# A change to a kernel

A Trainium2 kernel in raw Bass. Each change is traced through the code before it is run; then its result is given, and at the end why.

## The inputs

The reference program's inputs, by name, type and shape:

~~~text
x: float32 [8, 256, 160]
ctx_768: float32 [8, 512, 96]
L0_xattn_Wq: float32 [160, 160]
L0_xattn_Wk: float32 [96, 160]
L0_xattn_Wv: float32 [96, 160]
L0_xattn_Wq_ca: float32 [4, 160]
L0_xattn_Wk_ca: float32 [96, 160]
L0_xattn_Wv_ca: float32 [96, 160]
L0_xattn_Wout: float32 [160, 160]
L0_xattn_b_out: float32 [160]
L1_xattn_g1: float32 [160]
L1_xattn_be1: float32 [160]
L1_xattn_wq1: float32 [160, 1280]
L1_xattn_wk1: float32 [160, 1280]
L1_xattn_wv1: float32 [160, 1280]
L1_xattn_wo1: float32 [1280, 160]
L1_xattn_bo1: float32 [160]
L1_xattn_g2: float32 [160]
L1_xattn_be2: float32 [160]
L1_xattn_wq2: float32 [160, 1280]
L1_xattn_wk2: float32 [96, 1280]
L1_xattn_wv2: float32 [96, 1280]
L1_xattn_wo2: float32 [1280, 160]
L1_xattn_bo2: float32 [160]
L1_xattn_g3: float32 [160]
L1_xattn_be3: float32 [160]
L1_xattn_w_ff1: float32 [160, 1280]
L1_xattn_b_ff1: float32 [1280]
L1_xattn_w_ff2: float32 [640, 160]
L1_xattn_b_ff2: float32 [160]
~~~

## The kernel

This version passes the check below. Parts that the changes do not touch are left out, as marked.

~~~python
import math
from contextlib import ExitStack
import numpy as np
import concourse.bass as bass
from concourse import mybir
F32 = mybir.dt.float32
F32R = mybir.dt.float32r
BF16 = mybir.dt.bfloat16
F16 = mybir.dt.float16
ACT = mybir.ActivationFunctionType
ALU = mybir.AluOpType
AX = mybir.AxisListType
P = 128
NB, SEQ, HID = 8, 256, 160
QT = SEQ // P
NT = NB * QT
HA, HB = P, HID - P
REP = P // HB
CTX, CDIM = 512, 96
HEADS, DH = 20, 64
# ... lines 21 to 25 left out
DV = DH + 1
# ... lines 27 to 30 left out
class Ring:
# ... lines 32 to 36 left out
    def count(self, kind, period, pos, which=None):
# ... lines 38 to 50 left out
    def read(self, kind, period, key):
        return self.count(kind, period, self.keys[kind].index(key) + 1, False)
# ... lines 53 to 60 left out
        for before in self.BEFORE[kind]:
# ... lines 62 to 80 left out
def load_stacked(engine, out, w, semaphore):
    engine.dma_start(out, w[HA:HID, :][None, :, :].to_broadcast([REP, HB, w.shape[1]])).then_inc(semaphore, 16)
VECTORS = 5
def load_vectors(engine, g, be, bo, gain, shift, bo_row, semaphore):
    for out, v in ((gain, g), (shift, be)):
        column = v.rearrange("(p a) -> p a", a=1)
        engine.dma_start(out[:, 0:1], column[0:HA, :]).then_inc(semaphore, 16)
        load_stacked(engine, out[:, 1:2], column, semaphore)
    engine.dma_start(bo_row[:, :], bo.rearrange("(a n) -> a n", a=1).to_broadcast([P, HID])).then_inc(semaphore, 16)
class SelfWeights:
    PIECES = (("q", "a"), ("q", "b"), ("k", "a"), ("k", "b"), ("v", "a"), ("v", "b"), ("o", "a"))
    def __init__(self, nc, stack, dram):
        def sb(what, shape, dt):
            return stack.enter_context(nc.sbuf_tensor(f"sw_{what}", shape, dt))
# ... lines 95 to 106 left out
    def allocate_raw(self, stack):
        raw = stack.enter_context(self.nc.sbuf_tensor("sw_raw", [P, 2 * INNER], F32))
# ... lines 109 to 115 left out
    def load_pair(self, engine, n):
# ... lines 117 to 121 left out
        engine.dma_start(self.raw["a"], d["w" + "qkv"[n]][0:HA, :]).then_inc(self.loaded[0], 16)
        load_stacked(engine, self.raw["b"], d["w" + "qkv"[n]], self.loaded[1])
    def operands(self, n):
# ... lines 125 to 129 left out
        high, low, stacked = (t[:, :] for t in {"q": self.q, "k": self.k, "v": self.v}[w])
        return (raw, high, low, rows) if part == "a" else (raw, stacked, stacked, rows)
    def high(self, engine, n):
# ... lines 133 to 135 left out
        self.nc.scalar.copy(high, raw).then_inc(self.rounded, 1)
    def low(self, engine, n):
        engine.wait_ge(self.rounded, n + 1)
        raw, high, low, rows = self.operands(n)
        self.nc.gpsimd.tensor_tensor(low[rows], raw[rows], high[rows], ALU.subtract).then_inc(self.split, 1)
        engine.wait_ge(self.split, n + 1)
class CrossWeights:
    PIECES = 4
    def __init__(self, nc, stack, dram):
        def sb(what, shape, dt=F32R):
            return stack.enter_context(nc.sbuf_tensor(f"cw_{what}", shape, dt, side="right"))
# ... lines 147 to 157 left out
    def allocate_raw(self, stack):
        self.raw = [stack.enter_context(self.nc.sbuf_tensor(f"cw_raw{i}", [P, INNER], F32)) for i in range(2)]
    def load(self, engine):
        d = self.dram
        engine.dma_start(self.raw[0][:, :], d["wq"][0:HA, :]).then_inc(self.loaded[0], 16)
# ... lines 163 to 168 left out
    def split_piece(self, engine, n):
        rows = (slice(0, P), slice(0, P), slice(0, CDIM), slice(0, CDIM))[n]
        low_rows = slice(P // 2, P) if n == 1 else rows
        high = (self.q[0], self.q[2], self.k[0], self.v[0])[n]
        low = (self.q[1], self.q[2], self.k[1], self.v[1])[n]
# ... lines 174 to 178 left out
        self.nc.gpsimd.tensor_tensor(low[low_rows, :], raw[low_rows, :], high[low_rows, :], ALU.subtract).then_inc(self.split, 1)
        engine.wait_ge(self.split, n + 1)
class LateRaw:
    def __init__(self, nc, stack, dram):
        self.dram = dram
        raw = stack.enter_context(nc.sbuf_tensor("lr_raw", [P, 4 * DFF], F32, side="right"))
        self.wo_h = stack.enter_context(nc.sbuf_tensor("lr_wo_h", [P, NCH, HID], BF16, side="right"))
        self.wo_l = stack.enter_context(nc.sbuf_tensor("lr_wo_l", [P, NCH, HID], F16, side="right"))
        self.gain, self.shift = (stack.enter_context(nc.sbuf_tensor(f"lr_{what}", [P, 2], F32, side="right")) for what in ("gain", "shift"))
        self.b1_col = stack.enter_context(nc.sbuf_tensor("lr_b1_col", [P, 2 * DFF // P], F32, side="right"))
# ... lines 189 to 196 left out
    def load_first(self, engine):
        w1 = self.dram["w1"]
        engine.dma_start(self.first_a, w1[0:HA, :]).then_inc(self.loaded, 16)
# ... lines 200 to 205 left out
def attention(nc, name, cross, x, ident, ctx_dram, weights, background):
# ... lines 207 to 210 left out
    MAX, MT, SCORE, WEIGH = 2, 3, 4, 5
    KEPT = 4
    def kept(parity, p):
        return (p + PAIRS % KEPT * parity) % KEPT
    SCALE = float(DH) ** -0.5
# ... lines 216 to 221 left out
    def extras(kind, s):
        out = []
        has_prev, has_nxt, has_cur = kind != "first", kind in ("first", "steady"), kind != "tail"
        if has_prev and s in (2, 3, 5):
            out.append(("ot", "prev", (s + 3) // 2))
        if cross and has_nxt and s == 4:
            out.append(("ctx", "nxt", 0))
        if has_nxt and s == 4:
            out.append(("ln", "nxt", 0))
        if has_prev and s in (6, 7):
            out.append(("out", "prev", s - 6))
        if has_cur and s in (8, 9):
            out.append(("ot", "cur", s - 8))
        out += [("v", "nxt", v) for v in (VALUES[0].get(s, ()) if has_nxt else ())]
        out += [("v", "cur", v) for v in (VALUES[1].get(s, ()) if has_cur else ())]
        return out
    def items(kind, s):
        cur, more = kind != "tail", extras(kind, s)
        last = ROUNDS - 1
        out = []
        if (s >= MT and cur) or (s < MT and kind != "first"):
            out.append((0, ("mt", s)))
# ... lines 244 to 261 left out
    ring = Ring(all_keys, NB, ("mt",))
    PRE = sum(key[1] == "pre" for key in ring.keys["first"])
    def projected_by(kind, s, period):
        key = ("kproj" if cross else "proj", (s - MAX) % PAIRS)
        if s >= MAX:
            return ring.read(kind, period, key)
        return ring.read("last", NB - 1, key) if kind == "tail" else ring.read("steady", period - 1, key)
    def before(s, d, cur, prev):
        if s >= d:
            return cur and (cur, s - d)
        return prev and (prev, s - d + PAIRS)
    stack = ExitStack()
    with stack:
        def sb(what, shape, dt):
            return stack.enter_context(nc.sbuf_tensor(f"{name}_{what}", shape, dt))
        def bank(what, n=1):
            return stack.enter_context(nc.psum_tensor(f"{name}_{what}", [P, n * 512], F32))
        def sem(what):
            return stack.enter_context(nc.semaphore(f"{name}_{what}"))
        wq, wk, wv = weights.q, weights.k, weights.v
        wo_h, wo_l = (background.wo_h, background.wo_l) if cross else (weights.wo_h, weights.wo_l)
        gain, shift, bo_row = weights.gain, weights.shift, weights.bo_row
# ... lines 284 to 289 stand in the diff
        ident_b = sb("ident_b", [P, P], BF16)
        xn = sb("xn", [P, QT, 2, P], F32)
        stats = sb("stats", [P, QT, 6], F32)
        mean_var = sb("mean_var", [P, QT, 2], F32)
        var_eps = sb("var_eps", [P, QT], F32)
        rstd = sb("rstd", [P, QT], F32)
        ln_t = sb("ln_t", [P, 2, SEQ], F32)
        ln_h = [sb(f"ln_h{i}", [P, 2, SEQ], F32R) for i in range(2)]
# ... lines 298 to 318 left out
        score_bank = bank("score", 2)
# ... lines 320 to 327 left out
        filled = sem("filled")
        emptied = sem("emptied")
        shifted = sem("shifted")
        stats_ready = sem("stats_ready")
# ... lines 332 to 339 stand in the diff
        max_filled = sem("max_filled")
        max_read = sem("max_read")
        max_hi = sem("max_hi")
        max_split = sem("max_split")
# ... lines 344 to 367 left out
            background.load_first(sp)
        @block.gpsimd
        def _(pool):
            def inverse_root(b):
# ... lines 372 to 378 stand in the diff
                pool.wait_ge(wo_hi, 1)
                nc.gpsimd.tensor_tensor(wo_l[:, :, :], background.wo, wo_h[:, :, :], ALU.subtract).then_inc(wo_split, 1)
            def split_maxima(batch, p):
                b, _ = batch
# ... lines 383 to 387 left out
            def slot(kind, s, cur, prev, nxt):
                if s == 2 and nxt is not None:
                    inverse_root(nxt[0])
                if s == 4 and prev is not None:
                    rows = x[:, bass.ds(prev[0] * QT, QT), :]
                    nc.gpsimd.tensor_tensor(rows, rows, bo_row[:, None, :].to_broadcast([P, QT, HID]), ALU.add).then_inc(x_bo_ready, 1)
                for r in range(ROUNDS):
                    if r == ROUNDS - 1 and (work := before(s, MAX, cur, prev)) is not None:
                        split_maxima(*work)
                    if (work := before(s, SCORE, cur, prev)) is not None:
                        (b, _), p = work
# ... lines 399 to 402 left out
                                                whole.bitcast(BF16)[:, 1::2], ALU.subtract).then_inc(probs_split, 1)
                if kind == "first":
                    if not cross and s < background.PIECES:
                        background.split_piece(pool, s)
# ... lines 407 to 412 stand in the diff
            nc.gpsimd.memset(minus[:, :], -1.0)
            nc.gpsimd.tensor_copy(ident_b[:, :], ident[:, :])
            nc.gpsimd.memset(maxima[:, :, :, :, :], 0.0)
            for i in range(2):
                ins = nc.gpsimd.memset(v_h[i][:, :, :, DH:DV], 1.0)
            ins.then_inc(consts, 1)
            periods(pool, slot)
        @block.scalar
        def _(act):
            def ln_transposed(kind, period, key, b):
                act.wait_ge(filled, ring.number(kind, period, key) + 1)
                bank_ = shared[ring.bank(kind, key)]
# ... lines 425 to 430 stand in the diff
                if what == "ln":
                    ln_transposed(kind, period, key, b)
                    return
                if what == "out":
                    return
                act.wait_ge(filled, ring.number(kind, period, key) + 1)
                bank_ = shared[ring.bank(kind, key)]
                if what == "ctx":
                    nc.scalar.copy(ctx_h[parity][:, :], bank_[0:CDIM, :]).then_inc(ctx_hi, 1)
                elif what == "v":
                    t, n = VU[i]
                    at, width = VN[n]
                    nc.scalar.copy(v_h[parity][:, t, at // DH:(at + width) // DH, 0:DH],
                                   bank_[:, 0:width].rearrange("p (h d) -> p h d", d=DH)).then_inc(v_hi, 1)
                elif what == "ot":
                    nc.scalar.copy(attn_th[:, 2 * i:2 * i + 2, :],
                                   bank_[:, :].rearrange("p (k q) -> p k q", k=2)).then_inc(attn_hi, 1)
            def projected(kind, s, cur, key):
                b, parity = cur
                act.wait_ge(filled, ring.number(kind, b, key) + 1)
                after(act, scored, b * RB + (s - KEPT + 1) * ROUNDS)
                at, width = (SEQ, KD) if key[0] == "kproj" else (0, SEQ if cross else SEQ + KD)
                nc.scalar.copy(qk_h[:, kept(parity, s), at:at + width], shared[ring.bank(kind, key)][:, 0:width]).then_inc(qk_hi, 1)
            def turn_shift(kind, period, key, work):
                act.wait_ge(filled, ring.number(kind, period, key) + 1)
                nc.scalar.copy(turned[:, work[1] % 2, :], shared[ring.bank(kind, key)][:, 0:SEQ]).then_inc(shifted, 1)
            def slot(kind, s, cur, prev, nxt):
                period = cur[0] if cur is not None else NB
                for r in range(ROUNDS):
                    if (work := before(s, SCORE, cur, prev)) is not None:
                        (b, _), p = work
                        n = p * ROUNDS + r
                        act.wait_ge(scored, b * RB + n + 1)
                        after(act, pv_done, b * PAIRS + p - 1)
                        nc.scalar.activation(probs[:, n % PR, :, :].rearrange("p j k -> p (j k)"), score_bank[:, :], ACT.Exp,
                                             scale=SCALE).then_inc(exped, 1)
# ... lines 467 to 478 stand in the diff
        @block.vector
        def _(dve):
            def statistics(b):
                for t in range(QT):
                    nc.vector.bn_stats(stats[:, t, :], x[:, b * QT + t, :]).then_inc(stats_ready, 1)
                dve.wait_ge(stats_ready, b * QT + QT)
                nc.vector.tensor_copy(stats_seen[:, :], stats[:, :, 0])
# ... lines 486 to 514 stand in the diff
                                            ALU.subtract).then_inc(emptied, 1)
                elif what == "v":
                    t, n = VU[i]
                    at, width = VN[n]
# ... lines 519 to 528 left out
                elif what == "out":
                    dve.wait_ge(x_bo_ready, b + 1)
                    dve.wait_ge(filled, ring.number(kind, period, key) + 1)
                    row = x[:, b * QT + i, :]
                    nc.vector.tensor_tensor(row, bank_[:, 0:HID], row, ALU.add).then_inc(emptied, 1)
            def projected(kind, s, cur, key):
# ... lines 535 to 538 left out
                nc.vector.tensor_tensor(qk_l[:, kept(parity, s), at:at + width], shared[ring.bank(kind, key)][:, 0:width],
                                        qk_h[:, kept(parity, s), at:at + width], ALU.subtract).then_inc(emptied, 1)
            def slot(kind, s, cur, prev, nxt):
                period = cur[0] if cur is not None else NB
                for r in range(ROUNDS):
                    if (work := before(s, MAX, cur, prev)) is not None:
                        (b, _), p = work
                        dve.wait_ge(max_filled, b * RB + p * ROUNDS + r + 1)
                        if cross:
                            out, scores = top[:, p % 2, r, :], max_bank[:, :].rearrange("p (j k) -> p j k", j=2)
                        else:
# ... lines 550 to 557 stand in the diff
                        if key[0] in ("proj", "kproj"):
                            projected(kind, s, cur, key)
                        else:
                            extra(kind, period, key, {"cur": cur, "prev": prev, "nxt": nxt}[key[1]])
                if s == 1 and nxt is not None:
                    statistics(nxt[0])
                if (work := before(s, WEIGH, cur, prev)) is not None:
                    (b, parity), p = work
                    dve.wait_ge(pv_done, b * PAIRS + p + 1)
                    sums = pv_bank[:, 0:4 * DV].rearrange("p (g d) -> p g d", d=DV)
                    nc.vector.reciprocal(recip[:, :], sums[:, :, DH]).then_inc(recip_ready, 1)
                    dve.wait_ge(recip_ready, b * PAIRS + p + 1)
                    out = attn[:, :, kept(parity, p), :].rearrange("p t (h d) -> p h t d", h=2)
                    nc.vector.tensor_tensor(out, pv_bank[:, 0:4 * DV].rearrange("p (h t d) -> p h t d", h=2, t=QT)[:, :, :, 0:DH],
# ... lines 572 to 578 stand in the diff
            periods(dve, slot)
        @block.tensor
        def _(pe):
            def claim(kind, period, key):
                by_vector, by_scalar = ring.free(kind, period, key)
                after(pe, emptied, by_vector)
                after(pe, shifted, by_scalar)
                return shared[ring.bank(kind, key)]
            def extra(kind, period, key, batch):
                b, parity = batch
                what, _, i = key
                h, low = ln_h[parity], ln_l[parity]
# ... lines 591 to 595 left out
                elif what == "ln":
                    pe.wait_ge(xn_ready, b + 1)
                    bank_ = claim(kind, period, key)
                    for c in range(2):
                        for t in range(QT):
                            mm = nc.tensor.transpose(bank_[:, c * SEQ + t * P:c * SEQ + (t + 1) * P], xn[:, t, c, :], ident[:, :])
                elif what == "v":
# ... lines 603 to 606 left out
                    if cross:
                        if i == 0:
                            pe.wait_ge(emptied, ring.read(kind, period, ("ctx", key[1], 0)))
                        passes = [(ctx_h[parity][:, tok], wv[0][:, col]), (ctx_l[parity][:, tok], wv[0][:, col]),
                                  (ctx_h[parity][:, tok], wv[1][:, col])]
                    else:
                        if i == 0:
                            pe.wait_ge(ln_ready, b + 1)
                        passes = [(h[:, 0, tok], wv[0][:, col]), (low[:, tok], wv[0][:, col]),
# ... lines 616 to 625 left out
                elif what == "out":
                    bank_ = claim(kind, period, key)
                    if i == 0:
                        pe.wait_ge(emptied, ring.read(kind, period, ("ot", "prev", 4)))
# ... lines 630 to 635 left out
            def queries(out, h, low, w, col):
                for n, (lhs, rhs) in enumerate(((w[0], h[:, 0, :]), (w[0], low[:, :]), (w[1], h[:, 0, :]), (w[2], h[:, 1, :]))):
                    mm = nc.tensor.matmul(out, lhs[:, col], rhs, start=n == 0, stop=n == 3)
                return mm
            def project(kind, s, cur, key):
# ... lines 641 to 647 left out
                else:
                    if s == 0:
                        pe.wait_ge(ln_ready, b + 1)
                    mm = queries(bank_[:, 0:SEQ], ln_h[parity], ln_l[parity], wq, col)
                    if not cross:
                        mm = queries(bank_[:, SEQ:2 * SEQ], ln_h[parity], ln_l[parity], wk, col)
                mm.then_inc(filled, 1)
            def find_max(kind, s, r, work, period):
                (b, parity), p = work
# ... lines 657 to 670 left out
            def less_max(r, work):
                (b, parity), p = work
# ... lines 673 to 675 left out
                for j, half in enumerate(HALF):
                    nc.tensor.matmul(score_bank[:, j * 512:(j + 1) * 512].rearrange("p (c q) -> p c q", c=2), minus[half, :],
                                     turned[half, p % 2, None, :].to_broadcast([DH, 2, SEQ]), start=True, stop=False)
            def score(r, work):
                (b, parity), p = work
                at = kept(parity, p)
                for c in range(2):
                    keys = slice(SEQ + (2 * r + c) * P, SEQ + (2 * r + c + 1) * P)
                    for m, (ks, qs) in enumerate(((qk_h, qk_h), (qk_h, qk_l), (qk_l, qk_h))):
                        for j, half in enumerate(HALF):
                            mm = nc.tensor.matmul(score_bank[:, j * 512 + c * SEQ:j * 512 + (c + 1) * SEQ], ks[half, at, keys],
                                                  qs[half, at, 0:SEQ], start=False, stop=c == 1 and m == 2)
                mm.then_inc(scored, 1)
            def weigh(kind, s, group, work):
                (b, parity), p = work
                j, t = group // QT, group % QT
                if group == 0:
                    pe.wait_ge(probs_split, b * RB + (p + 1) * ROUNDS)
                    after(pe, attn_ready, b * PAIRS + p)
                    if p == 0:
                        pe.wait_ge(emptied, ring.read(kind, b, ("v", "cur", len(VU) - 1)))
# ... lines 697 to 707 left out
                    mm.then_inc(pv_done, 1)
            def slot(kind, s, cur, prev, nxt):
                period = cur[0] if cur is not None else NB
# ... lines 711 to 720 stand in the diff
                        if key[0] == "mt":
                            (b, _), p = before(s, MT, cur, prev)
                            bank_ = claim(kind, period, key)
# ... lines 724 to 728 left out
                        elif key[0] == "weigh":
                            weigh(kind, s, key[1], before(s, WEIGH, cur, prev))
                        elif key[0] in ("proj", "kproj"):
                            project(kind, s, cur, key)
                        else:
                            extra(kind, period, key, {"cur": cur, "prev": prev, "nxt": nxt}[key[1]])
                if cross and kind == "first" and s == PAIRS - 1:
                    pe.wait_ge(wo_split, 1)
            for key in ring.keys["first"][:PRE]:
# ... lines 738 to 740 left out
def feed_forward(nc, x, ident, w2, raw, out_dram):
    name = "ff"
    FCH = DFF // P
    stack = ExitStack()
    with stack:
        def sb(what, shape, dt):
            return stack.enter_context(nc.sbuf_tensor(f"{name}_{what}", shape, dt))
        def bank(what):
            return stack.enter_context(nc.psum_tensor(f"{name}_{what}", [P, 512], F32))
        def sem(what):
            return stack.enter_context(nc.semaphore(f"{name}_{what}"))
# ... lines 752 to 758 left out
        low_rows = sb("low_rows", [P, 1], F32)
        stats_seen = sb("stats_seen", [P, QT], F32)
        xn = sb("xn", [P, QT, 2, P], F32)
        stats = sb("stats", [P, QT, 6], F32)
        mean_var = sb("mean_var", [P, QT, 2], F32)
        var_eps = sb("var_eps", [P, QT], F32)
        rstd = sb("rstd", [P, QT], F32)
        ln_t = sb("ln_t", [P, 2, SEQ], F32)
        ln_h = [sb(f"ln_h{i}", [P, 2, SEQ], F32R) for i in range(2)]
# ... lines 768 to 784 left out
        rstd_ready = sem("rstd_ready")
        xn_ready = sem("xn_ready")
        turned = sem("turned")
        ln_hi = sem("ln_hi")
        ln_ready = sem("ln_ready")
# ... lines 790 to 808 left out
        def _(sp):
            sp.dma_start(raw_2[:, :, :], w2.rearrange("(k p) n -> p k n", p=P)).then_inc(second, 16)
            def period(cur, prev, nxt, third):
                if prev is None:
                    return
                b, parity = prev
# ... lines 815 to 820 left out
        def _(pool):
            def inverse_root(b):
                pool.wait_ge(var_ready, b + 1)
                nc.gpsimd.tensor_tensor(var_eps[:, :], mean_var[:, :, 1], eps[:, :], ALU.add).then_inc(var_eps_ready, 1)
                pool.wait_ge(var_eps_ready, b + 1)
                nc.gpsimd.tensor_tensor(rstd[:, :], var_eps[:, :], half_neg[:, :], ALU.pow).then_inc(rstd_ready, 1)
            def low(b, parity, j):
# ... lines 828 to 830 left out
            def period(cur, prev, nxt, third):
                if prev is not None:
                    b = prev[0]
                    rows = x[:, bass.ds(b * QT, QT), :]
                    nc.gpsimd.tensor_tensor(rows, rows, b2_row[:, None, :].to_broadcast([P, QT, HID]), ALU.add).then_inc(x_b2_ready, 1)
# ... lines 836 to 849 left out
        def _(act):
            def ln_transposed(b, parity):
                act.wait_ge(turned, b + 1)
                after(act, ln_ready, b)
                for c in range(2):
                    nc.scalar.activation(ln_t[:, c, :], ln_bank[:, c * SEQ:(c + 1) * SEQ], ACT.Identity,
                                         bias=shift[:, c:c + 1], scale=gain[:, c:c + 1]).then_inc(ln_hi, 1)
                act.wait_ge(ln_hi, b * 3 + 2)
                nc.scalar.copy(ln_h[parity][:, :, :], ln_t[:, :, :]).then_inc(ln_hi, 1)
            def gate(b, j):
                act.wait_ge(hid_filled, b * FCH + j + 1)
                nc.scalar.activation(gated[:, j, :], hid_bank[j][:, SEQ:2 * SEQ], ACT.Gelu_apprx_tanh,
                                     bias=b1_col[:, FCH + j:FCH + j + 1]).then_inc(gelu_ready, 1)
            def high(b, parity, j):
                act.wait_ge(hid_ready, b * FCH + j + 1)
                nc.scalar.copy(hid_h[parity][:, j, :], hid[:, j, :]).then_inc(hid_hi, 1)
# ... lines 866 to 876 left out
            nc.scalar.copy(w1_h[:, :], raw_1a[:, :]).then_inc(rounded, 1)
            nc.scalar.copy(w1_s[:, :], raw_1b[:, :]).then_inc(rounded, 1)
# ... lines 879 to 881 left out
        def _(dve):
            half = slice(P // 2, P)
            def statistics(b):
# ... lines 885 to 888 left out
                for t in range(QT):
                    ins = nc.vector.bn_aggr(mean_var[:, t, :], stats[:, t, :])
                ins.then_inc(var_ready, 1)
            def normalise(b):
                dve.wait_ge(rstd_ready, b + 1)
                after(dve, turned, b)
                for t in range(QT):
                    row = x[:, b * QT + t, :]
                    nc.vector.tensor_scalar(xn[:, t, 0, :], row[:, 0:HA], mean_var[:, t, 0:1], rstd[:, t:t + 1],
                                            ALU.subtract, ALU.mult)
                    ins = nc.vector.tensor_scalar(xn[:, t, 1, :].rearrange("p (r f) -> p r f", r=REP),
                                                  row[:, None, HA:HID].to_broadcast([P, REP, HB]),
                                                  mean_var[:, t, 0:1], rstd[:, t:t + 1], ALU.subtract, ALU.mult)
                ins.then_inc(xn_ready, 1)
            def ln_parts(b, parity):
                h, low = ln_h[parity], ln_l[parity]
                dve.wait_ge(ln_hi, b * 3 + 3)
                nc.vector.tensor_tensor(low[:, :], ln_t[:, 0, :], h[:, 0, :], ALU.subtract)
                nc.vector.scalar_tensor_tensor(h[:, 1, :], h[:, 1, :], low_rows[:, 0:1], ln_t[:, 1, :],
                                               ALU.mult, ALU.add).then_inc(ln_ready, 1)
            def result(b, t):
                dve.wait_ge(x_b2_ready, b + 1)
                dve.wait_ge(out_filled, b * QT + t + 1)
                row = x[:, b * QT + t, :]
                nc.vector.tensor_tensor(row, out_bank[t][:, 0:HID], row, ALU.add).then_inc(part_ready, 1)
                dve.wait_ge(part_ready, b * QT + t + 1)
                nc.vector.tensor_tensor(row, out_bank[t][:, HID:2 * HID], row, ALU.add).then_inc(y_ready, 1)
            def period(cur, prev, nxt, third):
                for j in range(FCH):
                    if cur is not None:
# ... lines 919 to 921 left out
                        nc.vector.scalar_tensor_tensor(hid[:, j, :], hid_bank[j][:, 0:SEQ], b1_col[:, j:j + 1],
                                                       gated[:, j, :], ALU.add, ALU.mult).then_inc(hid_ready, 1)
# ... lines 924 to 948 left out
        def _(pe):
            def turn(b):
                pe.wait_ge(xn_ready, b + 1)
# ... lines 952 to 956 left out
            def hidden(b, parity, j):
                after(pe, hid_ready, (b - 1) * FCH + j + 1)
                h, low = ln_h[parity], ln_l[parity]
# ... lines 960 to 979 left out
            def period(cur, prev, nxt, third):
                for j in range(FCH):
                    if cur is not None:
                        if j == 0:
                            pe.wait_ge(ln_ready, cur[0] + 1)
# ... lines 985 to 992 left out
AH, AD, APAD = 8, 20, 32
APAIRS = AH // 2
TOK = 4
# ... lines 996 to 1024 left out
class Order:
# ... lines 1026 to 1037 left out
    def read(self, key):
        n = self.place[key]
        return n + 1 - self.by_scalar[n]
# ... lines 1041 to 1047 left out
def adapter(nc, x, x_dram, const, ident_tile, shapes, ctx_dram, l0, self_weights):
# ... lines 1049 to 1052 left out
    MAX, MT, SCORE, WEIGH = 2, 3, 4, 5
    KEPT = 4
# ... lines 1055 to 1057 left out
    SCALE = float(AD) ** -0.5
# ... lines 1059 to 1066 left out
    def items(g):
        out = []
        def add(step, what, offset, *n):
# ... lines 1070 to 1113 left out
    with stack:
        def sb(what, shape, dt):
            return stack.enter_context(nc.sbuf_tensor(f"{name}_{what}", shape, dt))
        def bank(what, n=1):
            return stack.enter_context(nc.psum_tensor(f"{name}_{what}", [P, n * 512], F32))
        def sem(what):
            return stack.enter_context(nc.semaphore(f"{name}_{what}"))
# ... lines 1121 to 1212 left out
        emptied = sem("emptied")
# ... lines 1214 to 1247 left out
        def _(sp):
            def rows(b):
                sp.dma_start(ctx_rows[b % 2][:, :, :], ctx_dram[b, :, :].rearrange("(t p) c -> p t c", p=P)).then_inc(rows_in[b % 2], 16)
            def last_columns(b):
                for t in range(QT):
                    sp.dma_start(x_last[b % 2][:, t, :].rearrange("p (r f) -> p r f", r=REP),
                                 x_dram[b, t * P:(t + 1) * P, None, HA:HID].to_broadcast([P, REP, HB])).then_inc(last_in[b % 2], 16)
# ... lines 1255 to 1259 left out
            sp.dma_start(raw_q[:, 1, :], w_last[None, :, :].to_broadcast([REP, HB, HID])).then_inc(proj_in, 16)
# ... lines 1261 to 1263 left out
            sp.dma_start(raw_qca[:, HID:].rearrange("p (r f) -> p r f", r=REP - 1),
                         l0["Wq_ca"][:, None, HA:HID].to_broadcast([TOK, REP - 1, HB])).then_inc(first_in, 16)
            sp.dma_start(raw_kca, l0["Wk_ca"]).then_inc(branch_in, 16)
            for b in range(NB):
                sp.dma_start(c_rep[:, b, :], ctx_dram[b, KEYS:CTX, :][None, :, :].to_broadcast([3 * AH, TOK, CDIM])).then_inc(tokens_in, 16)
# ... lines 1269 to 1288 left out
        def _(pool):
# ... lines 1290 to 1308 left out
            def mask_tokens(b):
                after(pool, q_scored, (b - 1) * 2)
                nc.gpsimd.tensor_tensor(c_m[b % 2][0:3 * HT, :, :], c_s[:, b, None, :].to_broadcast([3 * HT, AH, CDIM]),
                                        const["ht_mask"][0:3 * HT, :, None].to_broadcast([3 * HT, AH, CDIM]),
                                        ALU.mult).then_inc(cm_ready, 1)
            def slot(g):
# ... lines 1315 to 1318 left out
                if (b := batch(g, 8)) is not None:
# ... lines 1320 to 1322 left out
                    nc.gpsimd.tensor_tensor(rows, rows, bo_row[:, None, :].to_broadcast([P, QT, HID]), ALU.add).then_inc(x_bo_ready, 1)
# ... lines 1324 to 1338 left out
                if g in PIECE:
                    pool.wait_ge(probs_split, issued(g, SCORE))
# ... lines 1341 to 1345 left out
        def _(act):
# ... lines 1347 to 1349 left out
            nc.scalar.copy(thrice(wk_h, slice(0, CDIM)), once(raw_k[:, :])).then_inc(rounded, 1)
            act.wait_ge(zeroed, 3)
            nc.scalar.copy(thrice(wq_h, whole), once(raw_q[:, 0, :])).then_inc(rounded, 1)
            nc.scalar.copy(thrice(wq_s, whole), once(raw_q[:, 1, :])).then_inc(rounded, 1)
            def extra(key):
# ... lines 1355 to 1360 left out
                if what == "mt":
                    for half in HALF:
                        row = slice(half.start, half.start + 1)
                        ins = nc.scalar.copy(q_s[row, b % KEPT, :], bank_[row, 0:SEQ])
                    ins.then_inc(turned, 1)
                elif what == "q":
                    nc.scalar.copy(q_t[:, :], bank_[:, 0:SEQ]).then_inc(qk_hi, 1)
                elif what == "k":
                    nc.scalar.copy(k_t[:, :], bank_[:, 0:KEYS]).then_inc(qk_hi, 1)
                elif what == "x":
                    nc.scalar.copy(x_h[j][:, :, :], bank_[:, :].rearrange("p (c q) -> p c q", c=2)).then_inc(x_hi, 1)
                elif what == "ctx":
                    nc.scalar.copy(ctx_h[j][0:CDIM, :], bank_[0:CDIM, :]).then_inc(ctx_hi, 1)
                elif what == "v":
                    for c in range(2):
                        ins = nc.scalar.copy(v_h[j][:, 2 * key[2] + c, :, 0:AD], bank_[:, c * SEQ:(c + 1) * SEQ].rearrange(
                            "p (h d) -> p h d", d=APAD)[:, :, 0:AD])
                    ins.then_inc(v_hi, 1)
                elif what == "ot":
                    nc.scalar.copy(attn_th[:, :], bank_[:, 0:SEQ])
                    nc.scalar.copy(attn_tb[0:HB, :], bank_[0:HB, SEQ:2 * SEQ]).then_inc(attn_hi, 1)
                elif what == "rows":
                    after(act, q_scored, (b - 1) * 2)
                    nc.scalar.copy(r_s[j][0:3 * HT, :], bank_[0:3 * HT, 0:SEQ]).then_inc(r_hi, 1)
                elif what == "d1":
                    nc.scalar.copy(hs1_t[:, 0, :], bank_[:, 0:CDIM])
                    nc.scalar.copy(hs1_t[0:HB, 1, :], bank_[0:HB, CDIM:2 * CDIM]).then_inc(turned, 1)
                elif what == "e1":
                    rows = slice(b % 4 * HT, (b % 4 + 1) * HT)
                    nc.scalar.copy(p2_t[rows, :], bank_[0:HT, 0:CDIM]).then_inc(turned, 1)
                elif what == "e3":
                    nc.scalar.copy(branch[:, j, 0, :], bank_[0:CDIM, 0:HID]).then_inc(branch_hi, 1)
            def slot(g):
                for step in range(ROUNDS):
                    if (p := pair(g, SCORE)) is not None:
                        n = p * ROUNDS + step
                        if n == 0:
                            act.wait_ge(emptied, order.read(("vo",)))
                        act.wait_ge(scored, n + 1)
                        after(act, pv_done, p - 1)
                        nc.scalar.activation(probs[:, n % PR, :, :].rearrange("p j k -> p (j k)"), score_bank[:, :], ACT.Exp,
                                             scale=SCALE).then_inc(exped, 1)
                    for at, key in items(g):
                        if at != step or key[0] in SETUP or key[0] in ("weigh", "top", "qw"):
                            continue
                        if key[0] == "s2":
                            act.wait_ge(emptied, order.read(("d2", key[1])))
                            nc.scalar.activation(p2[:, :, :], s2[:, :, :], ACT.Exp, scale=SCALE).then_inc(exp2, 1)
                        elif key[0] == "xv":
                            if key[1] > 0:
                                act.wait_ge(filled, order.filled(("qw", key[1] - 1)))
                            nc.scalar.copy(xv_h[:, :, :, 0:AD], tokens(key[1])).then_inc(xv_hi, 1)
                        elif key[0] == "qs":
# ... lines 1414 to 1417 left out
                            nc.scalar.activation(probs_q[:, t, 0:AH * CDIM].rearrange("p (j k) -> p j k", j=2),
                                                 score_bank[:, :].rearrange("p (j k) -> p j k", j=2)[:, :, 0:APAIRS * CDIM],
                                                 ACT.Exp, scale=SCALE).then_inc(q_exped, 1)
# ... lines 1421 to 1430 left out
            pad_heads(nc.scalar.copy, wk_pad, raw_kca).then_inc(padded, 1)
            act.wait_ge(out_in, OUT_LOADS * 16)
            act.wait_ge(zeroed, 8)
            nc.scalar.copy(wv_h[:, :, 0:AD], raw_v[:, :].rearrange("p (h d) -> p h d", d=AD)).then_inc(rounded, 1)
# ... lines 1435 to 1439 left out
        def _(dve):
# ... lines 1441 to 1454 left out
            def extra(key):
# ... lines 1456 to 1473 left out
                elif what == "v":
                    dve.wait_ge(v_hi, b * 2 + key[2] + 1)
                    for c in range(2):
                        ins = nc.vector.tensor_tensor(v_l[j][:, 2 * key[2] + c, :, :], bank_[:, c * SEQ:(c + 1) * SEQ].rearrange(
# ... lines 1478 to 1483 left out
                elif what == "out":
# ... lines 1485 to 1487 left out
                    row = x[:, b * QT + t, :]
# ... lines 1489 to 1523 left out
            def set_up(key):
# ... lines 1525 to 1535 left out
                elif what == "g2":
                    for c, rows in enumerate((P, HB)):
                        ins = nc.vector.tensor_copy(g2[0:rows, c, :, :].rearrange("p b (h t) -> p b h t", t=TOK),
                                                    bank_[0:rows, c * SEQ:(c + 1) * SEQ].rearrange("p (h b t) -> p b h t", h=AH, b=NB))
                    ins.then_inc(emptied, 1)
                elif what == "vt":
                    for c, rows in enumerate((P, HB)):
                        mask = const["feature_a" if c == 0 else "feature_b"]
                        ins = nc.vector.tensor_tensor(v2_t[0:rows, c, :].rearrange("p (b h t) -> p b h t", b=NB, h=AH),
# ... lines 1545 to 1549 left out
            def diagonal():
                dve.wait_ge(emptied, order.read(("wt",)))
                dve.wait_ge(zeroed, 6)
                for c, m in enumerate(("feature_a", "feature_b")):
                    for r in range(3):
                        ins = nc.vector.tensor_tensor(diag[:, c, r, :].rearrange("p (h t) -> p h t", t=TOK),
# ... lines 1556 to 1617 left out
        def _(pe):
# ... lines 1619 to 1624 left out
            def extra(key):
# ... lines 1626 to 1645 left out
                elif what == "v":
# ... lines 1647 to 1649 left out
                    for c in range(2):
                        t = key[2] * 2 + c
                        tok, out = slice(t * P, (t + 1) * P), bank_[:, c * SEQ:(c + 1) * SEQ]
                        high, low = (w[:, :, :].rearrange("p h d -> p (h d)") for w in (wv_h, wv_l))
# ... lines 1654 to 1783 left out
            def score(g, step, p):
                at, n = p % KEPT, p * ROUNDS + step
                if step == 0:
                    pe.wait_ge(turned, order.turned(("mt", p)))
                    after(pe, q_exped, extra_fills(g, 4))
                after(pe, exped, n)
                for c in range(2):
                    for j, half in enumerate(HALF):
                        mm = nc.tensor.matmul(score_bank[:, j * 512 + c * SEQ:j * 512 + (c + 1) * SEQ],
                                              k_s[half, at, (2 * step + c) * P:(2 * step + c + 1) * P], q_s[half, at, :],
                                              start=True, stop=True)
                mm.then_inc(scored, 1)
# ... lines 1796 to 1889 left out
                def sb(what, shape, dt=F32):
                    return adapter_stack.enter_context(nc.sbuf_tensor(what, shape, dt))
# ... lines 1892 to 1912 left out
~~~

## The check

Each version is built for the chip and then run in the instruction-level simulator with its race detector on. The run must end, and the outputs must be finite and agree with the reference within bounds. A version can fail by a data race, a semaphore race, a deadlock, NaN or inf, wrong values, a read of memory that it has not written, or a refusal by the build. The simulator fills memory that was never written with NaN and refuses most reads of bytes that still belong to an earlier tile.

## Change 1, to the kernel above

~~~diff
--- before.py
+++ after.py
@@ -284,6 +284,10 @@
         if not cross:
             background.allocate_raw(stack)
         half_neg = sb("half_neg", [P, QT], F32)
+        neg = sb("neg", [P, QT], F32)
+        neg_mean = sb("neg_mean", [P, QT], F32)
+        offset = sb("offset", [P, QT], F32)
+        low_rows = sb("low_rows", [P, 1], F32)
         eps = sb("eps", [P, QT], F32)
         stats_seen = sb("stats_seen", [P, QT], F32)
         minus = sb("minus", [P, P], BF16)
@@ -332,8 +336,10 @@
         var_ready = sem("var_ready")
         var_eps_ready = sem("var_eps_ready")
         rstd_ready = sem("rstd_ready")
+        offset_ready = sem("offset_ready")
         xn_ready = sem("xn_ready")
         lnt_ready = sem("lnt_ready")
+        ln_hi = sem("ln_hi")
         ln_ready = sem("ln_ready")
         v_hi = sem("v_hi")
         qk_hi = sem("qk_hi")
@@ -372,7 +378,10 @@
                 pool.wait_ge(var_ready, b + 1)
                 nc.gpsimd.tensor_tensor(var_eps[:, :], mean_var[:, :, 1], eps[:, :], ALU.add).then_inc(var_eps_ready, 1)
                 pool.wait_ge(var_eps_ready, b + 1)
+                nc.gpsimd.tensor_tensor(neg_mean[:, :], mean_var[:, :, 0], neg[:, :], ALU.mult)
                 nc.gpsimd.tensor_tensor(rstd[:, :], var_eps[:, :], half_neg[:, :], ALU.pow).then_inc(rstd_ready, 1)
+                pool.wait_ge(rstd_ready, b + 1)
+                nc.gpsimd.tensor_tensor(offset[:, :], neg_mean[:, :], rstd[:, :], ALU.mult).then_inc(offset_ready, 1)
             def split_wo():
                 pool.wait_ge(background.wo_in, 16)
                 nc.gpsimd.tensor_copy(wo_h[:, :, :], background.wo).then_inc(wo_hi, 1)
@@ -407,6 +416,7 @@
                     if cross and s == 2:
                         split_wo()
             nc.gpsimd.memset(half_neg[:, :], -0.5)
+            nc.gpsimd.memset(neg[:, :], -1.0)
             nc.gpsimd.memset(eps[:, :], EPS).then_inc(filler, 1)
             pool.wait_ge(filler, 1)
             inverse_root(0)
@@ -425,6 +435,16 @@
                 nc.scalar.activation(ln_t[:, 0, :], bank_[:, 0:SEQ], ACT.Identity, bias=shift[:, 0:1], scale=gain[:, 0:1])
                 nc.scalar.activation(ln_t[:, 1, :], bank_[:, SEQ:2 * SEQ], ACT.Identity, bias=shift[:, 1:2],
                                      scale=gain[:, 1:2]).then_inc(lnt_ready, 1)
+                act.wait_ge(lnt_ready, b + 1)
+                nc.scalar.copy(ln_h[b % 2][:, :, :], ln_t[:, :, :]).then_inc(ln_hi, 1)
+            def normalise(b):
+                act.wait_ge(offset_ready, b + 1)
+                for t in range(QT):
+                    row, scaled = x[:, b * QT + t, :], dict(bias=offset[:, t:t + 1], scale=rstd[:, t:t + 1])
+                    nc.scalar.activation(xn[:, t, 0, :], row[:, 0:HA], ACT.Identity, **scaled)
+                    ins = nc.scalar.activation(xn[:, t, 1, :].rearrange("p (r f) -> p r f", r=REP),
+                                               row[:, None, HA:HID].to_broadcast([P, REP, HB]), ACT.Identity, **scaled)
+                ins.then_inc(xn_ready, 1)
             def extra(kind, period, key, batch):
                 b, parity = batch
                 what, _, i = key
@@ -467,12 +487,15 @@
                     for at, key in items(kind, s):
                         if at != r or key[0] == "weigh":
                             continue
+                        if key[0] == "mt" and s == 3 and nxt is not None:
+                            normalise(nxt[0])
                         if key[0] == "mt":
                             turn_shift(kind, period, key, before(s, MT, cur, prev))
                         elif key[0] in ("proj", "kproj"):
                             projected(kind, s, cur, key)
                         else:
                             extra(kind, period, key, {"cur": cur, "prev": prev, "nxt": nxt}[key[1]])
+            normalise(0)
             for key in ring.keys["first"][:PRE]:
                 extra("first", 0, key, (0, 0))
             periods(act, slot)
@@ -486,29 +509,16 @@
                 for t in range(QT):
                     ins = nc.vector.bn_aggr(mean_var[:, t, :], stats[:, t, :])
                 ins.then_inc(var_ready, 1)
-            def normalise(b):
-                dve.wait_ge(rstd_ready, b + 1)
-                for t in range(QT):
-                    row = x[:, b * QT + t, :]
-                    nc.vector.tensor_scalar(xn[:, t, 0, :], row[:, 0:HA], mean_var[:, t, 0:1], rstd[:, t:t + 1],
-                                            ALU.subtract, ALU.mult)
-                    ins = nc.vector.tensor_scalar(xn[:, t, 1, :].rearrange("p (r f) -> p r f", r=REP),
-                                                  row[:, None, HA:HID].to_broadcast([P, REP, HB]),
-                                                  mean_var[:, t, 0:1], rstd[:, t:t + 1], ALU.subtract, ALU.mult)
-                ins.then_inc(xn_ready, 1)
             def extra(kind, period, key, batch):
                 b, parity = batch
                 what, _, i = key
                 bank_ = shared[ring.bank(kind, key)]
                 if what == "ln":
                     h, low = ln_h[parity], ln_l[parity]
-                    dve.wait_ge(lnt_ready, b + 1)
-                    nc.vector.tensor_copy(h[:, :, :], ln_t[:, :, :]).then_inc(emptied, 1)
-                    dve.wait_ge(emptied, ring.read(kind, period, key))
-                    nc.vector.tensor_tensor(low[:, :], ln_t[:, 0, :], h[:, 0, :], ALU.subtract)
-                    nc.vector.tensor_tensor(h[HB:2 * HB, 1, :], ln_t[HB:2 * HB, 1, :], h[HB:2 * HB, 1, :], ALU.subtract)
-                    nc.vector.tensor_tensor(h[3 * HB:P, 1, :], ln_t[3 * HB:P, 1, :], h[3 * HB:P, 1, :],
-                                            ALU.subtract).then_inc(ln_ready, 1)
+                    dve.wait_ge(ln_hi, b + 1)
+                    nc.vector.tensor_tensor(low[:, :], ln_t[:, 0, :], h[:, 0, :], ALU.subtract).then_inc(emptied, 1)
+                    nc.vector.scalar_tensor_tensor(h[:, 1, :], h[:, 1, :], low_rows[:, 0:1], ln_t[:, 1, :],
+                                                   ALU.mult, ALU.add).then_inc(ln_ready, 1)
                 elif what == "ctx":
                     dve.wait_ge(ctx_hi, b + 1)
                     nc.vector.tensor_tensor(ctx_l[parity][:, :], bank_[0:CDIM, :], ctx_h[parity][:, :],
@@ -550,8 +560,6 @@
                             out = top[:, p % 2, :, :].rearrange("p t j -> p j t")
                             scores = max_bank[:, :].rearrange("p (j t k) -> p j t k", j=2, t=QT)
                         nc.vector.reduce_max(out, scores, AX.X).then_inc(max_read, 1)
-                    if s == 3 and r == 0 and nxt is not None:
-                        normalise(nxt[0])
                     for at, key in items(kind, s):
                         if at != r or key[0] in ("weigh", "mt"):
                             continue
@@ -572,7 +580,10 @@
                                             recip[:, :].rearrange("p (h t) -> p h t", h=2)[:, :, :, None].to_broadcast([P, 2, QT, DH]),
                                             ALU.mult).then_inc(attn_ready, 1)
             statistics(0)
-            normalise(0)
+            nc.vector.memset(low_rows[0:HB, :], 0.0)
+            nc.vector.memset(low_rows[HB:2 * HB, :], -1.0)
+            nc.vector.memset(low_rows[2 * HB:3 * HB, :], 0.0)
+            nc.vector.memset(low_rows[3 * HB:P, :], -1.0)
             for key in ring.keys["first"][:PRE]:
                 extra("first", 0, key, (0, 0))
             dve.wait_ge(consts, 1)
@@ -711,10 +722,10 @@
                 for r in range(ROUNDS):
                     if (work := before(s, SCORE, cur, prev)) is not None:
                         less_max(r, work)
+                    if (work := before(s, SCORE, cur, prev)) is not None:
+                        score(r, work)
                     if (work := before(s, MAX, cur, prev)) is not None:
                         find_max(kind, s, r, work, period)
-                    if (work := before(s, SCORE, cur, prev)) is not None:
-                        score(r, work)
                     for at, key in items(kind, s):
                         if at != r:
                             continue
~~~

### Trace

1. Hunks in order.
- SBUF: `neg`, `neg_mean`, `offset` are [P, 2] F32 and `low_rows` is [P, 1] F32, 28 bytes per partition before padding.
- Semaphores `offset_ready` and `ln_hi` are added.
- Pool `inverse_root`: adds `neg_mean = mean * neg`, then `offset = neg_mean * rstd` behind a wait.
- Pool preamble: memset of `neg`.
- ScalarE `ln_transposed`: waits on its own `lnt_ready`, copies `ln_t` to `ln_h`, increments `ln_hi`. ScalarE gains `normalise(b)`.
- ScalarE slot: `normalise(nxt[0])` before the `mt` item at s == 3, and `normalise(0)` before the PRE items.
- VectorE: loses `normalise` and the `tensor_copy` into `h`. The `ln` branch becomes one subtract and one `scalar_tensor_tensor`.
- VectorE preamble: four memsets of `low_rows`.
- TensorE: `score` moves ahead of `find_max`.

2. New pool operands. Is `neg` written before its first read? `memset(neg)` precedes `memset(eps).then_inc(filler, 1)`, followed by `pool.wait_ge(filler, 1)`. The earlier memsets on that queue share that signal; the Trainium skill calls GpSimd's queue strict FIFO, and each core handles the same 16 partitions in all these operations. `neg_mean` precedes `rstd`, and `pool.wait_ge(rstd_ready, b + 1)` precedes the read of both. All operands are SBUF, legal for GpSimd. Closed.

3. `mean_var` reuse. VectorE formerly waited on `rstd_ready`; does anything still hold `statistics(b+1)` until the pool has read batch b's means? The chain is `offset_ready` b+1, ScalarE `normalise(b)`, `xn_ready` b+1, TensorE transposes, `filled`, ScalarE copy, `ln_hi` b+1, VectorE `dve.wait_ge(ln_hi, b + 1)`. For b = 0 this wait lies in the PRE loop, before `statistics(1)` at s == 1. For b = 1 it lies at s == 4 of period 0, before `statistics(2)` in period 1. For b = 7 no further statistics follow. Closed by that wait.

4. `rstd`, `offset` and `xn` reuse. The pool rewrites `rstd` for b+1 only after `var_ready` b+2, which follows VectorE's wait on `ln_hi` b+1, hence after `normalise(b)` was read by the transposes. ScalarE rewrites `xn` only after `offset_ready` b+2, on the same chain. `normalise` reads rows of `x` for a batch whose rows the pool changes one period after it is `cur`; the pool has by then passed `var_ready` or `exped` waits from later ScalarE work. Closed.

5. ScalarE placement. Does an `mt` item exist at s == 3 when `nxt` exists? `(s >= MT and cur)` with MT = 3 appends `(0, ("mt", 3))`, and `nxt` implies `cur`. So r = 0, once per period, seven calls, plus `normalise(0)`: eight increments of `xn_ready` for eight batches. Its wait is fed by the pool at the start of s == 2, itself fed by VectorE at the end of s == 1; neither needs ScalarE's slot 3. At the start, `statistics(0)` and `inverse_root(0)` need nothing from ScalarE. No cycle. The activation takes `[P, 1]` bias and scale pointers, which the Trainium skill's ScalarE page allows. The arithmetic is x*rstd - mean*rstd, equal to the old formula.

6. `ln_t` and `ln_h`. Can ScalarE overwrite `ln_t` while VectorE reads batch b-1? TensorE's `project` waits `ln_ready` b at s == 0, before the `ln` transposes at s == 4 whose `filled` ScalarE needs. `ln_h[b % 2]` of batch b-2 was consumed by matmuls issued earlier, and the skill says matmuls complete in program order. `act.wait_ge(lnt_ready, b + 1)` covers both activations through FIFO order. Closed. `emptied` still gets one increment per `ln`, after ScalarE has read the bank, so ring counts stand.

7. Values of the second half. Rows 0-31 and 64-95 get 0*h + ln_t, rounded again to F32R; rows 32-63 and 96-127 get ln_t - h. The removed lines subtracted at `HB:2 * HB` and `3 * HB:P`, the same rows. The signs agree.

8. Reordered TensorE work. Does `score(p = s-4)` need the `find_max` of the same slot, pair s-2? `score` itself has no wait; its keys for pair p were required by `find_max(p)` two slots earlier. `less_max` still comes first, opening the bank with `start=True`. Scores now increment `scored` earlier. Lines inside `find_max` and `less_max` are left out, but both keep their own internal order. For deadlock, ScalarE's exp of round r needs `scored` and the `pv_done` of an earlier pair, VectorE's maximum only `max_filled`, and neither score nor maximum waits for the other in the printed lines. Closed as far as printed.

9. `low_rows`. Who orders its writes before the first `scalar_tensor_tensor`? The four lines such as `nc.vector.memset(low_rows[3 * HB:P, :], -1.0)` carry no `then_inc`. They follow `statistics(0)`, whose `var_ready` increment comes before them, so the whole chain `var_ready`, `offset_ready`, `xn_ready`, `filled`, `ln_hi` starts ahead of the memsets. The wait `dve.wait_ge(ln_hi, 1)` therefore orders nothing about them.

10. Is the queue enough? The first `ln` runs: wait `ln_hi`, subtract into `low`, then `scalar_tensor_tensor(... low_rows[:, 0:1] ...)`. The subtract's `emptied` increment is not waited on by VectorE before that instruction. The Trainium skill's VectorE page says the DRAIN does not make a same-engine read-after-write safe, naming a `[P,1]` operand read stale; it also reports that one intervening operation removes the effect on silicon. Here the subtract intervenes, so the value is very likely right, but nothing signals completion. `recip_ready`, `stats_ready` and `part_ready` are each waited on by VectorE itself for exactly such a dependency. `dve.wait_ge(consts, 1)` comes after the PRE loop and concerns the pool.

11. If PRE holds other keys before `ln` in the cross block, an `emptied` signal issued after the memsets might feed a later wait. The PRE order is left out, and the `ln` branch lost its own `emptied` wait, so no printed line supplies the edge.

12. Weighing. Arithmetic, counts, reuse and deadlock all close. What remains is the write of `low_rows` on VectorE and its first read there with no semaphore between them. Values would probably be correct, so a fault would be expected as a report of unordered accesses rather than wrong numbers. The doubt is whether a detector accepts VectorE's program order with an operation between. The likelier forecast is a data race on `low_rows` at the first `scalar_tensor_tensor`.

Verdict before the run: it fails with a data race (chance of passing: 40 in 100).

### Result

The version failed with a data race.

~~~text
RaceCondition: Single-core race (core 0)
READ(self_low_rows) without proper synchronization with prior op WRITE(self_low_rows) which is DVE instruction #436, but this READ is only synchronized with DVE instructions through #435.
Prior Instruction I-7305 : DVE Memset out=[dt.float32@self_low_rows_set:[[1, 32], [1, 1]]] mode=Const constant=0 
Current Instruction I-7311 : DVE TensorScalarPtr out=[dt.float32r@self_ln_h0_set+256:[[512, 128], [1, 256]]] in=[dt.float32r@self_ln_h0_set+256:[[512, 128], [1, 256]], dt.float32@self_low_rows_set:[[1, 128], [1, 1]], dt.float32@self_ln_t_set+256:[[512, 128], [1, 256]]] op0=AluOpType.mult reverse0=False op1=AluOpType.add reverse1=False apply_transpose=False is_tensor_scalar_addr=False is_scalar_tensor_tensor=True is_tensor_tensor_scan=False negate_second_output=False  update:S[self_ln_ready]++1
~~~

## Trying a fix

Step 9 found it. Write #436, I-7305, is the first `low_rows` memset; READ I-7311 is the `scalar_tensor_tensor`, ordered only through #435, likely the last `bn_aggr`, which increments `var_ready`. Putting the memsets before `statistics(0)` brings them under that chain without another semaphore.

~~~diff
--- before.py
+++ after.py
@@ -580,9 +580,9 @@
                                             recip[:, :].rearrange("p (h t) -> p h t", h=2)[:, :, :, None].to_broadcast([P, 2, QT, DH]),
                                             ALU.mult).then_inc(attn_ready, 1)
-            statistics(0)
             nc.vector.memset(low_rows[0:HB, :], 0.0)
             nc.vector.memset(low_rows[HB:2 * HB, :], -1.0)
             nc.vector.memset(low_rows[2 * HB:3 * HB, :], 0.0)
             nc.vector.memset(low_rows[3 * HB:P, :], -1.0)
+            statistics(0)
             for key in ring.keys["first"][:PRE]:
                 extra("first", 0, key, (0, 0))
~~~

The four memsets now precede the `bn_aggr` that increments `var_ready`, so the wait on `ln_hi` also covers them, since the report counts VectorE instructions as a prefix. No count, space or semaphore changes, and no wait gains a new source, so no deadlock is added. The remaining risk is a second fault hidden by this early stop, perhaps in the reordered score work or a left-out line. That risk looks modest. Chance of passing: 86 in 100.

The patched version passed the check.

The run shows that a place before the `var_ready` increment is enough for the memsets, and it showed no second fault; the patched version was not run on a chip. The patch cures the fault: the existing chain to `dve.wait_ge(ln_hi, b + 1)` now covers all four writes, with no new semaphore. That the last `bn_aggr` is #435 stays a guess.

## Why change 1 failed

The rule is the message's: program order on VectorE does not count as synchronization. A write there needs an increment, its own or that of a later compute instruction on that engine, whose chain reaches a wait before the read, or an explicit drain between the two. Before the change there was no constant to order: the removed subtracts chose the rows by slices.

On a chip, the VectorE page says DRAIN does not make such a read safe, but that one intervening DVE operation removed the measured effect. The subtract intervenes here, and the `ln_hi` chain crosses several engines, so likely only the checker objects; not run on a chip.

The trace in hindsight. The forecast was right, and steps 9 and 10 decided it. Step 3's placing of the first wait in the PRE loop, and the doubt in step 11, rest on left-out PRE order; step 8 rests partly on the left-out body of `find_max`, and step 4's `exped` waits are not printed for the Pool. The result settles the doubt of step 12: the detector does not accept VectorE's program order, even with an operation between. The first message names only the self block, so it leaves step 11 open; the patched version moves the writes in both blocks, so its pass does not settle that step either. That pass, with the reordered score work and the ScalarE `normalise` kept, agrees with the trace in showing no second fault.

To carry over. When a change adds a constant written and read on VectorE, check that the write carries an increment, or precedes that of a later compute instruction on that engine, whose chain reaches a wait before the first read, or that an explicit drain stands between the two. A wait fed by an earlier increment does not cover it.
